# A change to a kernel

A Trainium2 kernel in raw Bass. Each change is traced through the code before it is run; then its result is given, and at the end why.

## The inputs

From the reference program:

~~~python
kernel_name = 'mk_conv_seq_d4_conv_nchw512_r2_7fae48'
~~~

The reference program's inputs, by name, type and shape:

~~~text
x: float32 [4, 256, 32, 32]
L0_conv_Wq: float32 [32, 256]
L0_conv_bq: float32 [32]
L0_conv_Wk: float32 [32, 256]
L0_conv_bk: float32 [32]
L0_conv_Wv: float32 [256, 256]
L0_conv_bv: float32 [256]
L0_conv_gamma: float32 [1]
L1_conv_gn_scale: float32 [256]
L1_conv_gn_bias: float32 [256]
L1_conv_wq: float32 [256, 256]
L1_conv_bq: float32 [256]
L1_conv_wk: float32 [256, 256]
L1_conv_bk: float32 [256]
L1_conv_wv: float32 [256, 256]
L1_conv_bv: float32 [256]
L1_conv_wo: float32 [256, 256]
L1_conv_bo: float32 [256]
L2_conv_ln1_g: float32 [256]
L2_conv_ln1_b: float32 [256]
L2_conv_wq: float32 [256, 256]
L2_conv_wkv: float32 [256, 64]
L2_conv_wo: float32 [256, 256]
L2_conv_ln2_g: float32 [256]
L2_conv_ln2_b: float32 [256]
L2_conv_ff_ln1_g: float32 [256]
L2_conv_ff_ln1_b: float32 [256]
L2_conv_ff_w1: float32 [256, 256]
L2_conv_ff_b1: float32 [256]
L2_conv_ff_ln2_g: float32 [256]
L2_conv_ff_ln2_b: float32 [256]
L2_conv_ff_w2: float32 [256, 256]
L2_conv_ff_b2: float32 [256]
L3_conv_norm_g: float32 [256]
L3_conv_norm_b: float32 [256]
L3_conv_wq: float32 [256, 256]
L3_conv_bq: float32 [256]
L3_conv_wk: float32 [256, 256]
L3_conv_bk: float32 [256]
L3_conv_wv: float32 [256, 256]
L3_conv_bv: float32 [256]
L3_conv_wo: float32 [256, 256]
L3_conv_bo: float32 [256]
~~~

## The kernel

This version passes the check below. Parts that the changes do not touch are left out, as marked.

~~~python
from contextlib import ExitStack
import concourse.bass as bass
from concourse import mybir
F32 = mybir.dt.float32
F32R = mybir.dt.float32r
BF16 = mybir.dt.bfloat16
ALU = mybir.AluOpType
ACT = mybir.ActivationFunctionType
AX_X = mybir.AxisListType.X
P = 128
B, C, N = 4, 256, 1024
CT = C // P
NT = N // P
HALF = 512
NB = N // HALF
TPH = HALF // P
# ... lines 17 to 19 left out
SLOTS = 4
ACC = 3
VECS = ["L0_bv", "L1_g", "L1_b", "L1_bq", "L1_bk", "L1_bv", "L1_bo", "L2_ln1_g", "L2_ln1_b",
# ... lines 23 to 29 stand in the diff
FEED_FORWARD = ("wo", "ln2b", "f1b", "ta", "w1", "f2b", "tg", "w2")
FILLS = ("xt", "xn", "q2", "kv", "vt", "wo", "ta", "w1", "tg", "w2")
LAG = 2
NORM_PIECES = 6
def attention_order(layer):
# ... lines 35 to 41 stand in the diff
            out.append(("s", i + 3))
        if TPH - 1 <= i < NT - 1:
            out.append(("o", 0, i - TPH + 1))
    if layer != "L1":
        out[-2:] = [out[-1], out[-2]]
    last = [("o", 1, i) for i in range(TPH)]
    if layer == "L1":
        last = [("xt", 0), last[0], last[1], ("xn", 0), last[2], ("q2", 0), last[3]]
# ... lines 50 to 53 left out
        hg, ib = blocks[k]
# ... lines 55 to 73 left out
    for k, (hg, ib) in enumerate(blocks):
# ... lines 75 to 100 left out
def ring_units():
    units = []
    last = [-1] * SLOTS
    def add(name, eng, held):
        s = min((s for s in range(SLOTS) if s != ACC or not held), key=lambda s: last[s])
        last[s] = len(units)
        units.append((name, eng, s, (0, 1)))
    def accumulated(name, eng, banks):
        last[ACC] = len(units)
        units.append((name, eng, ACC, banks))
    def attention(l):
        held = False
        for e in attention_order(l):
            held = held or e == ("s", NT - 2)
            if e[0] == "o":
                ct, j0 = divmod(e[2] * TPH, NT)
# ... lines 117 to 125 left out
    for l in ("L1", "L3"):
        if l == "L3":
            held = False
            for e in causal_schedule():
# ... lines 130 to 134 left out
                        accumulated(event_name(e), "act", (0, 1))
                        held = e[1] + 1 < len(causal_blocks())
# ... lines 137 to 144 stand in the diff
    kinds = ("q", "k", "v", "t", "xn", "kv", "ta")
    return [u[0] for u in units if u[0].split(".")[1].rstrip("0123456789") in kinds]
def build(nc, t):
# ... lines 148 to 166 left out
    H_PARTS = 5
# ... lines 168 to 176 left out
    with ExitStack() as ctx:
        def sem(name):
            return ctx.enter_context(nc.semaphore(name))
# ... lines 180 to 189 left out
        def shared(name, shape, at, dtype=F32):
            return place(name, shape, at, dtype)[0]
        def sb(name, shape, dtype=F32):
            tensor, end = place(name, shape, top[0], dtype)
            top[0] = (end + 31) // 32 * 32
            return tensor
        def pair(name, shape, at=None):
            size = 4
            for d in shape[1:]:
                size *= d
            if at is None:
                return sb(f"{name}_hi", shape, F32R), sb(f"{name}_lo", shape, F32R)
            return shared(f"{name}_hi", shape, at, F32R), shared(f"{name}_lo", shape, at + size, F32R)
        KIB = 1024
        r_xin, r_x, r_q, r_k, r_v = region(8), region(8), region(16), region(16), region(16)
# ... lines 205 to 219 stand in the diff
        max_cols = shared("max_cols", [P, 2, TPH, P], r_k + 8 * KIB)
        sums = shared("sums", [P, 2, HALF], r_k + 12 * KIB)
        heads_out = pair("heads_out", [P, HG, N], r_v)
        cprobs = shared("cprobs", [P, 4, 4, HALF], r_t)
        qs = shared("qs", [P, NB, HEADS, HALF], r_t + 32 * KIB, F32R)
# ... lines 225 to 229 left out
        raw_at = [r_t]
        def raw(name, shape):
            tensor, raw_at[0] = place(name, shape, raw_at[0])
            return tensor
        raw_qk0 = raw("raw_qk0", [P, 2, CT, P])
# ... lines 235 to 250 stand in the diff
        wo2, ffw1, ffw2 = pair("wo2", [P, HG, C]), pair("ffw1", [P, CT, C]), pair("ffw2", [P, CT, C])
        bq2, bkv2 = sb("bq2", [P, HG]), sb("bkv2", [P, 1])
        bqk0 = sb("bqk0", [P, 2])
        gamma = sb("gamma", [P, 1])
        ln1_scaled = sb("ln1_scaled", [P, CT])
        vecs = sb("vecs", [P, len(VECS), CT])
        rows = sb("rows", [P, len(ROWS), C])
        consts = sb("consts", [P, 3, P])
        ones = sb("ones", [P, DH])
        half_neg = sb("half_neg", [P, 4])
# ... lines 261 to 266 stand in the diff
        gn_sq, gn_sc, gn_msc, gn_nb = (sb(f"gn_{s}", [P, CT]) for s in ("sq", "sc", "msc", "nb"))
        var_eps, rstd = sb("var_eps", [P, NORMS, 4]), sb("rstd", [P, NORMS, 4])
        ln_stats, ln_mv = sb("ln_stats", [P, NORMS, TPH, 6]), sb("ln_mv", [P, NORMS, TPH, 2])
        part_max = sb("part_max", [P, TPH, 2, 4])
        cmax = sb("cmax", [P, 2, TPH, 4])
# ... lines 272 to 277 left out
        ring = ctx.enter_context(nc.psum_tensor("ring", [P, SLOTS, 2, HALF], F32))
        acc = ring[:, ACC, :, :]
        weights_in = {l: sem(f"weights_in_{l}") for l in ("L0", "L1", "L2", "L3")}
# ... lines 281 to 284 left out
        y_free = sem("y_free")
        ring_filled = sem("ring_filled")
# ... lines 287 to 289 left out
        row_max_ready = sem("row_max_ready")
# ... lines 291 to 293 left out
        h_hi, h_lo = sem("h_hi"), sem("h_lo")
# ... lines 295 to 305 left out
        prep_hi = sem("prep_hi")
# ... lines 307 to 310 left out
        def slot(name):
            return ring[:, where[name][0], :, :]
        def flat(name):
            return slot(name).rearrange("p b n -> p (b n)")
        def wait_read(eng, b, name):
            e = reader[name]
            eng.wait_ge(act_read if e == "act" else dve_read, (b + 1) * total[e] + rank[name])
        def wait_filled(eng, b, name):
            eng.wait_ge(ring_filled, b * U + (number[name] + 1))
        def wait_hi(eng, b, name):
            eng.wait_ge(hi_ready, b * SPLITS + (half_no[name] + 1))
        def vec(name, ct):
            return vecs[:, VECS.index(name), ct:ct + 1]
# ... lines 324 to 328 left out
        ], "L1": [], "L2": [], "L3": []}
        LOADS["L0"].append((bqk0[:, :], t["L0_bqk"]))
        for i in range(2):
# ... lines 332 to 338 stand in the diff
        LOADS["L2"].append((rows[:, :, :], t["rows"].partition_broadcast(P)))
        def wait_loaded(eng, group):
            eng.wait_ge(weights_in[group], 16 * len(LOADS[group]))
        SPLIT = {"L0": [(raw_qk0[:, i, c, :], wqk0, (i, c), 1.0)
                        for i in range(2) for c in range(CT)] + [(raw_v0[:, c, :], wv0, (c,), gamma[:, 0:1])
                                                                  for c in range(CT)], "L2": []}
        for c in range(CT):
            SPLIT["L2"] += [(raw_q2[:, c, :], wq2, (c,), ln1_scaled[:, c:c + 1]),
                            (raw_kv2[:, c, :], wkv2, (c,), vec("L2_ln1_g", c)),
# ... lines 348 to 361 stand in the diff
            x_dram = t["x"].rearrange("b (c p) h w -> b p c (h w)", p=P)
            y_dram = t["out"].rearrange("b (c p) h w -> b p c (h w)", p=P)
            for group, loads in LOADS.items():
                if group == "L3":
# ... lines 366 to 368 left out
            sp.sem_inc(y_free, 1)
            def moves(b):
                for ib in range(NB):
                    sl = slice(ib * HALF, (ib + 1) * HALF)
                    wait_read(sp, b, event_name(("q2", ib)))
                    for a in range(4):
                        for g, src in enumerate((q2[0], q2[0], q2[1])):
                            sp.dma_start(qs[DH * g:DH * (g + 1), ib, a::4, :].bitcast(F32),
                                         src[DH * a:DH * (a + 1), :, sl].bitcast(F32)).then_inc(stack_in[ib][a // 2], 16)
# ... lines 378 to 382 left out
                for ib in range(NB):
                    wait_read(sp, b, f"L3.o{ib}{CT - 1}")
                    sl = slice(ib * HALF, (ib + 1) * HALF)
                    sp.dma_start(y_dram[b][:, :, sl], y[:, :, sl]).then_inc(y_out, 16)
                sp.wait_ge(y_out, b * (16 * NB) + 16 * NB)
                sp.sem_inc(y_free, 1)
            with sp.Fori(0, B - 1) as b:
                wait_read(sp, b, f"L0.o{NB - 1}{CT - 1}")
# ... lines 391 to 423 left out
        def _(pe):
            mm = nc.tensor.matmul
            PASSES = ((0, 0), (0, 1), (1, 0))
            def open_unit(b, name):
                s, banks = where[name]
                before = {}
                for bank in banks:
                    same = [i for i, u in enumerate(units) if u[2] == s and bank in u[3]]
                    earlier = [i for i in same if i < number[name]]
                    i, back = (earlier[-1], 0) if earlier else (same[-1], 1)
                    key = (units[i][1], back)
                    before[key] = max(before.get(key, i), i)
                for (_, back), i in before.items():
                    wait_read(pe, b - back if back else b, units[i][0])
                return slot(name)
            def product(out, terms, first=True, last=True):
                every = [(w[i], m[j]) for w, m in terms for i, j in PASSES]
                for n, (w, m) in enumerate(every):
                    ins = mm(out, w, m, start=first and n == 0, stop=last and n == len(every) - 1)
                return ins
            def output_products(l, out):
                wait_loaded(pe, l)
                for ci in range(CT):
                    for m in range(CT):
                        mm(out[:, ci, 0:C], raws[l, "wv"][:, m, ci * P:(ci + 1) * P], raws[l, "woT"][:, m, :],
# ... lines 449 to 456 stand in the diff
            wait_loaded(pe, "L2")
            out = ring[:, 1, 0, :]
            for hg in range(HG):
                for c in range(CT):
                    mm(out[:, hg:hg + 1], raw_q2[:, c, hg * P:(hg + 1) * P], vec("L2_ln1_b", c),
# ... lines 462 to 471 left out
            def project(b, name, weights, src, sl):
                o = open_unit(b, name)
                for bank, w in enumerate(weights):
                    last = product(o[:, bank, :], [([w(i, c) for i in (0, 1)], [s[:, c, sl] for s in src])
                                                   for c in range(CT)])
                last.then_inc(ring_filled, 1)
            def token_project(b, name, src, w, t0, n=TPH):
                o = open_unit(b, name).rearrange("p b (s c) -> p (b s) c", c=C)
                for i in range(n):
                    sl = slice((t0 + i) * P, (t0 + i + 1) * P)
                    last = product(o[:, i, :], [([s[:, c, sl] for s in src], [u[:, c, :] for u in w])
                                                for c in range(CT)])
                last.then_inc(ring_filled, 1)
            def full_attention(b, l):
                def scores(ti):
                    o = open_unit(b, f"{l}.s{ti}")
                    ts = slice(ti * P, (ti + 1) * P)
                    for hf in range(NB):
                        keys = slice(hf * HALF, (hf + 1) * HALF)
# ... lines 491 to 497 stand in the diff
                    o = open_unit(b, f"{l}.t{ti}").rearrange("p b (s n) -> p (b s) n", n=P)
                    pe.wait_ge(probs_scaled, b * (3 * NT) + FULL_NO[l] * NT + ti + 1)
                    for j in range(NT):
                        last = nc.tensor.transpose(o[:, j, :], probs[:, ti % 2, j * P:(j + 1) * P], ident)
                    last.then_inc(ring_filled, 1)
                def values(ib, quarter):
                    ct, j0 = divmod(quarter * TPH, NT)
                    if j0 == 0:
                        open_unit(b, f"{l}.o{ib}{ct}")
                    last = product(acc[:, ct, :], [([s[:, j, ct * P:(ct + 1) * P] for s in vt],
                                                    [s[:, ib, j, :] for s in probsT])
                                                   for j in range(j0, j0 + TPH)],
# ... lines 510 to 526 stand in the diff
                        _, ib, quarter = e
                        if quarter == 0:
# ... lines 529 to 532 left out
            def token_half(hf):
                return slice(hf * HALF, (hf + 1) * HALF)
            def both(w):
                return [lambda i, c, ms=slice(m * P, (m + 1) * P): w[i][:, c, ms] for m in range(CT)]
            def group_normed(b, l):
# ... lines 538 to 540 left out
                mm(o[:, 0, 0:2 * CT], group_mean, gn_in[:, :, :].rearrange("p c s -> p (c s)"),
                   start=True, stop=True).then_inc(ring_filled, 1)
                pe.wait_ge(h_hi, b * H_PARTS + 2 * n)
# ... lines 544 to 549 left out
                pe.wait_ge(h_lo, b * H_PARTS + 2 * n)
                for m in range(CT):
                    for c in range(CT):
# ... lines 553 to 561 stand in the diff
                if kind not in FILLS:
                    return
                name = event_name(e)
                sl = token_half(hf)
                t0, n = PARTS[hf]
                at = (t0 % TPH) * P
                if kind == "xt":
                    wait_read(pe, b, f"L1.o{hf}{CT - 1}")
# ... lines 570 to 574 left out
                    last.then_inc(ring_filled, 1)
                elif kind in ("xn", "ta", "tg"):
                    if kind == "xn":
                        t0, n = hf * TPH, TPH
                    pe.wait_ge(ln_ready, b * len(ready) + ready.index(e) + 1)
# ... lines 580 to 582 left out
                            last = nc.tensor.transpose(o[:, c, i * P:(i + 1) * P], an[:, t0 + i, c * P:(c + 1) * P],
                                                       ident)
# ... lines 585 to 593 stand in the diff
                    for i in range(TPH):
                        last = nc.tensor.transpose(o[:, 0, i * P:(i + 1) * P],
                                                   an[:, 2 * hf + i // 2, (i % 2) * P:(i % 2 + 1) * P], ident)
                    last.then_inc(ring_filled, 1)
# ... lines 598 to 603 left out
                elif kind == "w2":
# ... lines 605 to 615 left out
                    last.then_inc(ring_filled, 1)
            def causal_layer(b):
                for e in schedule:
# ... lines 619 to 625 left out
                    if e[0] == "max":
                        _, _, ti, _, lo, hi, two = e
# ... lines 628 to 639 left out
                        last.then_inc(ring_filled, 1)
                    elif e[0] == "shift":
# ... lines 642 to 645 left out
                        last.then_inc(ring_filled, 1)
                    elif e[0] == "exp":
# ... lines 648 to 658 left out
                        last.then_inc(ring_filled, 1)
                    else:
# ... lines 661 to 664 left out
                        if jt == 0:
                            open_unit(b, event_name(e))
                            if hg == 0:
                                wait_read(pe, b, f"L2.vt{ib}")
# ... lines 669 to 678 left out
                        if jt == last_jt:
                            last.then_inc(ring_filled, 1)
            with pe.Fori(0, B) as b:
                pe.wait_ge(h_lo, b * H_PARTS + 1)
                for i, name in enumerate(("L0.q", "L0.k")):
# ... lines 684 to 687 left out
                    last.then_inc(ring_filled, 1)
# ... lines 689 to 693 left out
        def _(act):
            A = nc.scalar.activation
            act.wait_ge(prep_vecs, 1)
            for l in SPLIT_ORDER:
                wait_loaded(act, l)
                for src, two, idx, g in SPLIT[l]:
                    A(part(two, 0, idx), src, ACT.Identity, scale=g).then_inc(prep_hi, 1)
# ... lines 701 to 707 stand in the diff
                wait_filled(act, b, name)
                A(dst, flat(name) if src is None else src, ACT.Identity, bias=bias,
                  scale=scale).then_inc(hi_ready, 1)
            def full_attention(b, l):
                def exp(ti):
                    act.wait_ge(row_max_ready, b * (3 * NT) + FULL_NO[l] * NT + ti + 1)
                    if ti >= 2:
                        wait_filled(act, b, f"{l}.t{ti - 2}")
                    A(probs[:, ti % 2, :], flat(f"{l}.s{ti}"), ACT.Exp, bias=neg_max[:, ti:ti + 1],
                      accum_out=row_sum[:, ti:ti + 1]).then_inc(act_read, 1)
                def turned(ti):
                    ts = slice((ti % TPH) * P, (ti % TPH + 1) * P)
# ... lines 720 to 735 stand in the diff
                        exp(ti + 2)
            def pair_hi(b, name, dst, bias):
                wait_filled(act, b, name)
                for m in range(CT):
                    last = A(dst(m), slot(name)[:, m, :], ACT.Identity, bias=bias(m))
                last.then_inc(hi_ready, 1)
            def token_half(hf):
# ... lines 743 to 750 stand in the diff
                for hf in range(NB):
                    for c in range(CT):
                        last = A(h[0][:, c, token_half(hf)], x[:, c, token_half(hf)], ACT.Identity,
# ... lines 754 to 761 stand in the diff
                if kind not in FILLS:
                    return
                name = event_name(e)
                sl = token_half(hf)
                t0, n = PARTS[hf]
                tokens = slice(t0 * P, (t0 + n) * P)
                cols = slice((t0 % TPH) * P, (t0 % TPH + n) * P)
                if kind == "xt":
                    wait_filled(act, b, name)
# ... lines 771 to 777 stand in the diff
                    pair_hi(b, name, lambda m: q2[0][:, m, sl], lambda m: bq2[:, m:m + 1])
                elif kind == "kv":
                    wait_filled(act, b, name)
                    A(an[3 * DH:P, 2 * hf:2 * hf + 2, :].rearrange("p t c -> p (t c)"), slot(name)[3 * DH:P, 0, :],
                      ACT.Identity, bias=bkv2[3 * DH:P, :])
                    hi(b, name, ks[0:3 * DH, sl], slot(name)[0:3 * DH, 0, :], bias=bkv2[0:3 * DH, :])
                elif kind == "tg":
                    wait_filled(act, b, name)
                    for c in range(CT):
                        last = A(gelu[:, c, tokens], slot(name)[:, c, 0:n * P], ACT.Gelu,
                                 scale=vec("L2_f2_g", c), bias=vec("L2_f2_b", c))
# ... lines 789 to 794 left out
            def causal_layer(b):
                for e in schedule:
                    if len(e) == 2 and e[0] != "shift":
                        stage(b, e)
                    elif e[0] == "shift":
                        wait_filled(act, b, event_name(e))
                        nc.scalar.copy(max_rows[:, e[1] % 2, :], slot(event_name(e))[:, 0, :]).then_inc(act_read, 1)
# ... lines 802 to 808 left out
                    elif e[0] == "values" and e[2] == TPH * (blocks[e[1]][1] + 1) - 1:
# ... lines 810 to 813 left out
                        nc.scalar.copy(sums[:, 0:banks, :], acc[:, 0:banks, :]).then_inc(act_read, 1)
            act.wait_ge(x_in, 16)
            nc.scalar.copy(h[0][:, :, :], xin[:, :, :]).then_inc(h_hi, 1)
            with act.Fori(0, B) as b:
# ... lines 818 to 826 left out
                wait_filled(act, b, f"L3.o0{CT - 1}")
                act.wait_ge(x_in, b * 16 + 32)
                nc.scalar.copy(h[0][:, :, :], xin[:, :, :]).then_inc(h_hi, 1)
        @block.vector
        def _(dve):
            steps = [0]
            v = nc.vector
            def then(b, ins):
                steps[0] += 1
                ins.then_inc(dve_step, 1)
                dve.wait_ge(dve_step, b * DVE_STEPS + steps[0])
            def f32(ap):
                return ap.bitcast(F32)
            wait_loaded(dve, "L0")
            for c in range(CT):
                v.tensor_copy(f1b_wide[:, c, :], vec("L2_f1_b", c).broadcast_to([P, P]))
            v.tensor_copy(mask[:, 0, :], ident)
# ... lines 844 to 851 stand in the diff
            count = 0
            for l in SPLIT_ORDER:
                for src, two, idx, g in SPLIT[l]:
                    count += 1
                    dve.wait_ge(prep_hi, count)
                    v.scalar_tensor_tensor(out=part(two, 1, idx), in0=src, scalar=g, in1=f32(part(two, 0, idx)),
                                           op0=ALU.mult, op1=ALU.subtract)
                if l in OUTPUT_PRODUCT:
                    count += 1
                    o = ring[:, OUTPUT_PRODUCT[l][1], :, :]
# ... lines 862 to 868 stand in the diff
            v.tensor_copy(bkv2[:, :], o[:, 2:3])
            v.tensor_tensor(rows[:, 2, :], rows[:, 2, :], o[:, C:2 * C], ALU.add).then_inc(prep_done, 1)
# ... lines 871 to 873 left out
            def lo(b, name, dst, hi, src=None, bias=None, signal=True):
                wait_hi(dve, b, name)
                src = flat(name) if src is None else src
                if bias is None:
                    ins = v.tensor_tensor(dst, src, f32(hi), ALU.subtract)
                else:
                    ins = v.scalar_tensor_tensor(out=dst, in0=src, scalar=bias, in1=f32(hi), op0=ALU.add,
                                                 op1=ALU.subtract)
                if signal:
                    ins.then_inc(dve_read, 1)
            def pair_lo(b, name, dst, hi, bias):
                wait_hi(dve, b, name)
                for m in range(CT):
                    ins = v.scalar_tensor_tensor(out=dst(m), in0=slot(name)[:, m, :], scalar=bias(m), in1=f32(hi(m)),
                                                 op0=ALU.add, op1=ALU.subtract)
                ins.then_inc(dve_read, 1)
            def token_half(hf):
                return slice(hf * HALF, (hf + 1) * HALF)
            def queries_lo(b, l, hf):
# ... lines 893 to 908 stand in the diff
                    v.tensor_scalar(probs[:, ti % 2, :], probs[:, ti % 2, :], row_inv[:, ti:ti + 1],
                                    None, ALU.mult).then_inc(probs_scaled, 1)
                def turned(ti):
                    ts = slice((ti % TPH) * P, (ti % TPH + 1) * P)
                    ap = [s[:, ti // TPH, :, ts] for s in probsT]
                    lo(b, f"{l}.t{ti}", ap[1], ap[0], slot(f"{l}.t{ti}").rearrange("p b (s n) -> p (b s) n", n=P))
# ... lines 915 to 920 stand in the diff
                        wait_read(dve, b, f"{l}.o{ib}{ct}")
                        ins = v.bn_stats(gn_stats[:, ct, ib, :], dst[:, ct, sl])
# ... lines 923 to 944 stand in the diff
                    residual(0, 1)
                    turned(NT - 1)
                else:
                    turned(NT - 1)
# ... lines 949 to 958 left out
            def group_normed(b, l, dst):
# ... lines 960 to 968 left out
                v.tensor_tensor(gn_in[:, :, 1], gn_sq[:, :], var, ALU.add).then_inc(gn_in_ready, 1)
                wait_filled(dve, b, f"{l}.gn")
                v.tensor_copy(gn_out[:, :, :].rearrange("p c s -> p (c s)"),
                              slot(f"{l}.gn")[:, 0, 0:2 * CT]).then_inc(dve_read, 1)
# ... lines 973 to 975 left out
                v.scalar_tensor_tensor(out=var_eps[:, r, 0:CT], in0=gsq, scalar=EPS_GN, in1=gn_sq[:, :],
                                       op0=ALU.add, op1=ALU.subtract).then_inc(var_ready, 1)
# ... lines 978 to 980 left out
                v.tensor_tensor(gn_nb[:, :], vecs[:, VECS.index(f"{l}_b"), :], gn_msc[:, :],
                                ALU.subtract).then_inc(gn_coef_ready, 1)
                dve.wait_ge(gn_coef_ready, b * 2 + n)
                for hf in range(NB):
                    sl = token_half(hf)
                    for c in range(CT):
                        ins = v.tensor_scalar(h_full[:, c, sl], x[:, c, sl], gn_sc[:, c:c + 1], gn_nb[:, c:c + 1],
                                              ALU.mult, ALU.add)
                    then(b, ins)
                    dve.wait_ge(h_hi, b * H_PARTS + 2 * n + hf)
# ... lines 991 to 1000 stand in the diff
                for i in range(n):
                    ins = v.bn_stats(ln_stats[:, r, i, :], src[:, t0 + i, :])
                then(b, ins)
# ... lines 1004 to 1007 left out
                v.tensor_scalar(var_eps[:, r, 0:n], ln_mv[:, r, 0:n, 1], EPS_LN, None, ALU.add).then_inc(var_ready, 1)
                if gain is not None:
                    for i in range(n):
                        ins = v.scalar_tensor_tensor(out=dst[:, t0 + i, :], in0=src[:, t0 + i, :],
# ... lines 1012 to 1014 left out
            def norm_end(b, name, src, t0, n, dst, shift=None):
                r = norm_no[name]
                dve.wait_ge(rstd_ready, b * NORMS + r + 1)
                for i in range(n):
# ... lines 1019 to 1021 left out
                    else:
                        ins = v.scalar_tensor_tensor(out=dst[:, t0 + i, :], in0=src[:, t0 + i, :],
# ... lines 1024 to 1028 left out
            def stage(b, e):
                kind, hf = e
                name = event_name(e)
                sl = token_half(hf)
                t0, n = PARTS[hf]
                ts = slice(t0, t0 + n)
# ... lines 1035 to 1038 left out
                if kind == "xt":
                    if hf == 0:
                        v.memset(ks[3 * DH:3 * DH + 2, :].bitcast(F32), 1.0).then_inc(one_rows, 1)
                    wait_read(dve, b, name)
# ... lines 1043 to 1049 stand in the diff
                elif kind == "kv":
                    kv = slot(name)[:, 0, :]
                    wait_hi(dve, b, name)
                    lo(b, name, ks[DH:2 * DH, sl], ks[DH:2 * DH, sl], kv[DH:2 * DH, :], bias=bkv2[DH:2 * DH, :])
# ... lines 1054 to 1057 left out
                elif kind == "wo":
                    wait_filled(dve, b, name)
                    v.tensor_tensor(xs[:, ts, :], tiles, xs[:, ts, :], ALU.add).then_inc(dve_read, 1)
# ... lines 1061 to 1069 left out
                elif kind == "w1":
                    wait_filled(dve, b, name)
                    v.tensor_tensor(an[:, ts, :], tiles, rows[:, 2, :].unsqueeze(1).broadcast_to([P, n, C]),
                                    ALU.add).then_inc(dve_read, 1)
# ... lines 1074 to 1077 left out
                elif kind == "tg":
                    wait_read(dve, b, name)
                    then(b, v.tensor_copy(act2[0][:, :, cols], gelu[:, :, tokens]))
                    v.tensor_tensor(act2[1][:, :, cols], gelu[:, :, tokens], f32(act2[0][:, :, cols]),
                                    ALU.subtract).then_inc(act2_ready, 1)
# ... lines 1083 to 1089 left out
            def causal_layer(b):
                for e in schedule:
                    if len(e) == 2 and e[0] != "shift":
                        stage(b, e)
                    elif e[0] == "max":
# ... lines 1095 to 1101 left out
                        v.tensor_reduce(cols if ti < TPH else parts[:, ch, :], slot(name)[:, :, 0:n], AX_X,
                                        ALU.max, negate=True).then_inc(dve_read, 1)
                        if ch == 1:
                            wait_read(dve, b, name)
                            ins = v.tensor_tensor(cols, parts[:, 0, :], parts[:, 1, :], ALU.min)
                            if i == TPH - 1 and two == 1:
                                then(b, ins)
                        if e == last_max[kk]:
# ... lines 1110 to 1113 left out
                            v.tensor_tensor(max_cols[:, s, :, 1:P:DH], cmax[:, s, :, :], f32(cmax_hi[:, s, :, :]),
                                            ALU.subtract).then_inc(max_ready, 1)
                    elif e[0] == "norm":
                        _, kk, piece = e
                        hg, ib = blocks[kk]
                        sl = token_half(ib)
# ... lines 1120 to 1131 left out
                        else:
# ... lines 1133 to 1136 left out
                            v.tensor_tensor(heads_out[1][:, hg, to], sums[:, 0, cs], f32(heads_out[0][:, hg, to]),
                                            ALU.subtract).then_inc(out_ready, 1)
            def split_input(arrived, nth):
                dve.wait_ge(x_in, arrived)
                dve.wait_ge(h_hi, nth)
                v.tensor_tensor(h[1][:, :, :], xin[:, :, :], f32(h[0][:, :, :]), ALU.subtract).then_inc(h_lo, 1)
# ... lines 1143 to 1154 left out
def kernel(**inputs):
# ... lines 1156 to 1166 left out
        _np.eye(P, dtype=_np.float32),
# ... lines 1168 to 1170 left out
    arrays = {
# ... lines 1172 to 1180 left out
        "L2_wkv": _np.concatenate([i["L2_conv_wkv"][:, :DH]] * 3 + [i["L2_conv_wkv"][:, DH:]], axis=1),
        "L2_wo": i["L2_conv_wo"],
# ... lines 1183 to 1190 stand in the diff
    nc = _bacc.Bacc("TRN2", target_bir_lowering=False, num_devices=1)
    tensors = {n[:-5]: nc.dram_tensor(n, a.shape, _mybir.dt.from_np(a.dtype), kind="ExternalInput").ap()
               for n, a in arrays.items()}
    tensors["out"] = nc.dram_tensor("out_dram", (B, C, 32, 32), _mybir.dt.float32, kind="ExternalOutput").ap()
# ... lines 1195 to 1197 left out
~~~

## The check

Each version is built for the chip and then run in the instruction-level simulator with its race detector on. The run must end, and the outputs must be finite and agree with the reference within bounds. A version can fail by a data race, a semaphore race, a deadlock, NaN or inf, wrong values, a read of memory that it has not written, or a refusal by the build. The simulator fills memory that was never written with NaN and refuses most reads of bytes that still belong to an earlier tile.

## Change 1, to the kernel above

~~~diff
--- before.py
+++ after.py
@@ -23,7 +23,7 @@
         "L2_f1_g", "L2_f1_b", "L2_f2_g", "L2_f2_b", "L2_b2", "L3_g", "L3_b", "L3_bq", "L3_bk",
         "L3_bv", "L3_bo"]
 ROWS = ["ln2_g", "ln2_b", "ff_b1"]
-DVE_STEPS = 101
+DVE_STEPS = 117
 def causal_blocks():
     return [(0, 0), (1, 0), (0, 1), (1, 1)]
 PARTS = [(0, 4), (4, 2), (6, 2)]
@@ -35,7 +35,7 @@
     if layer == "L0":
         out = [("v", 0), ("s", 0), ("s", 1), ("s", 2), ("v", 1)]
     else:
-        out = [("q", 1), ("s", 0), ("s", 1), ("v", 0), ("s", 2), ("v", 1)]
+        out = [("v", 0), ("v", 1), ("s", 0), ("s", 1), ("q", 1), ("v", 2), ("s", 2), ("v", 3)]
     for i in range(NT):
         out.append(("t", i))
         if i + 3 < NT:
@@ -137,8 +137,7 @@
                 else:
                     add(event_name(e), "act" if e[0] in ("xt", "shift", "exp", "tg", "w2") else "dve", held)
         add(f"{l}.gn", "dve", False)
-        for u in ("q0", "k0", "k1"):
-            add(f"{l}.{u}", "dve", False)
+        add(f"{l}.q0", "dve", False)
         attention(l)
     return units
 def split_units(units):
@@ -205,15 +204,16 @@
         r_p, r_t, r_s = region(8), region(64), region(8)
         xin = shared("xin", [P, CT, N], r_xin)
         x = shared("x", [P, CT, N], r_x)
-        h = pair("h", [P, CT, N], r_t)
-        q, k = pair("q", [P, CT, N], r_q), pair("k", [P, CT, N], r_k)
+        h = pair("h", [P, CT, N], r_k)
+        h2 = pair("h2", [P, CT, N], r_t)
+        q = pair("q", [P, CT, N], r_q)
         qs0 = shared("qs0", [P, N], r_q, F32R)
-        ks0 = shared("ks0", [P, N], r_k, F32R)
+        ks0 = shared("ks0", [P, N], r_q + 4 * KIB, F32R)
         vt = pair("vt", [P, NT, C], r_v)
         probs = shared("probs", [P, 2, N], r_p)
         probsT = pair("probsT", [P, NB, NT, HALF], r_t)
         h_full = shared("h_full", [P, CT, N], r_p)
-        y = shared("y", [P, CT, N], r_k + 8 * KIB)
+        y = x
         q2 = pair("q2", [P, HG, N], r_q)
         ks = shared("ks", [P, N], r_k, F32R)
         max_rows = shared("max_rows", [P, 2, HALF], r_k + 4 * KIB, F32R)
@@ -235,16 +235,16 @@
         raw_v0 = raw("raw_v0", [P, CT, C])
         raws = {}
         for l in ("L1", "L3"):
-            for w in ("wqT", "wkT", "wv", "woT"):
+            for w in ("wq", "wk", "wv", "woT"):
                 raws[l, w] = raw(f"raw_{l}_{w}", [P, CT, C])
         raw_q2, raw_kv2 = raw("raw_q2", [P, CT, C]), raw("raw_kv2", [P, CT, P])
         raw_o2, raw_w1, raw_w2 = raw("raw_o2", [P, HG, C]), raw("raw_w1", [P, CT, C]), raw("raw_w2", [P, CT, C])
         f1b_wide = raw("f1b_wide", [P, CT, P])
         wqk0, wv0 = pair("wqk0", [P, 2, CT, P]), pair("wv0", [P, CT, C])
-        wq, wk, wvo, bqs, bvo = {}, {}, {}, {}, {}
+        wq, wvo, bqs, bvo = {}, {}, {}, {}
         for l in ("L1", "L3"):
-            wq[l], wk[l] = pair(f"{l}_wq", [P, CT, C]), pair(f"{l}_wk", [P, CT, C])
-            wvo[l] = pair(f"{l}_wvo", [P, CT, C])
+            wq[l] = pair(f"{l}_wqk", [P, CT, C])
+            wvo[l] = pair(f"{l}_wvo", [P, CT, C + 2])
             bqs[l] = sb(f"{l}_bqs", [P, CT])
             bvo[l] = sb(f"{l}_bvo", [P, CT])
         wq2, wkv2 = pair("wq2", [P, CT, C]), pair("wkv2", [P, CT, P])
@@ -261,6 +261,8 @@
         mask = sb("mask", [P, 2, P], BF16)
         ident, group_mean, causal = consts[:, 0, :], consts[:, 1, :], consts[:, 2, :]
         v2 = sb("v2", [P, NT, DH])
+        key_bias = sb("key_bias", [P, NT])
+        shift_max = sb("shift_max", [P, NT])
         neg_max, row_sum, row_inv = sb("neg_max", [P, NT]), sb("row_sum", [P, NT]), sb("row_inv", [P, NT])
         gn_stats = sb("gn_stats", [P, CT, 2 * NB, 6])
         gn_mv, gn_in, gn_out = sb("gn_mv", [P, CT, 2]), sb("gn_in", [P, CT, 2]), sb("gn_out", [P, CT, 2])
@@ -332,7 +334,7 @@
             LOADS["L0"].append((raw_qk0[:, i, :, :], t["L0_WqkT"][i].rearrange("(c p) o -> p c o", p=P)))
         LOADS["L2"].append((raw_kv2[:, :, :], t["L2_wkv"].rearrange("(c p) o -> p c o", p=P)))
         for l in ("L1", "L3"):
-            for w in ("wv", "woT", "wqT", "wkT"):
+            for w in ("wv", "woT", "wq", "wk"):
                 LOADS[l].append((raws[l, w][:, :, :], t[f"{l}_{w}"].rearrange("(c p) o -> p c o", p=P)))
         for dst, w in ((raw_q2, "wq"), (raw_w1, "w1"), (raw_o2, "wo"), (raw_w2, "w2")):
             LOADS["L2"].append((dst[:, :, :], t[f"L2_{w}"].rearrange("(c p) o -> p c o", p=P)))
@@ -348,14 +350,15 @@
                             (raw_o2[:, c, :], wo2, (c,), 1.0),
                             (raw_w1[:, c, :], ffw1, (c,), vec("L2_f1_g", c)),
                             (raw_w2[:, c, :], ffw2, (c,), 1.0)]
-        for l in ("L1", "L3"):
-            SPLIT[l] = [(raws[l, "wqT"][:, c, :], wq[l], (c,), C ** -0.5) for c in range(CT)]
-            SPLIT[l] += [(raws[l, "wkT"][:, c, :], wk[l], (c,), 1.0) for c in range(CT)]
+        SPLIT["L1"], SPLIT["L3"] = [], []
         def part(two, which, idx):
             ap = two[which]
             return ap[:, idx[0], idx[1], :] if len(idx) == 2 else ap[:, idx[0], :]
         SPLIT_ORDER = ("L0", "L1", "L2", "L3")
         OUTPUT_PRODUCT = {"L1": (1, ACC), "L3": (3, 0)}
+        QK_BANK = {"L1": 0, "L3": 1}
+        def qk_product(l):
+            return ring[:, 2, QK_BANK[l], :].rearrange("p (c o) -> p c o", o=C)
         block = ctx.enter_context(nc.Block())
         @block.sync
         def _(sp):
@@ -449,8 +452,19 @@
                            start=m == 0, stop=m == CT - 1)
                 for co in range(CT):
                     for m in range(CT):
-                        last = mm(out[:, co, C:C + 1], raws[l, "woT"][:, m, co * P:(co + 1) * P],
-                                  vec(f"{l}_bv", m), start=m == 0, stop=m == CT - 1)
+                        mm(out[:, co, C:C + 1], raws[l, "woT"][:, m, co * P:(co + 1) * P],
+                           vec(f"{l}_bv", m), start=m == 0, stop=m == CT - 1)
+                    for m in range(CT):
+                        mm(out[:, co, C + 1:C + 2], raws[l, "wk"][:, m, co * P:(co + 1) * P],
+                           vec(f"{l}_bq", m), start=m == 0, stop=m == CT - 1)
+                    for m in range(CT):
+                        mm(out[:, co, C + 2:C + 3], raws[l, "wq"][:, m, co * P:(co + 1) * P],
+                           vec(f"{l}_bk", m), start=m == 0, stop=m == CT - 1)
+                out = qk_product(l)
+                for ci in range(CT):
+                    for m in range(CT):
+                        last = mm(out[:, ci, :], raws[l, "wq"][:, m, ci * P:(ci + 1) * P], raws[l, "wk"][:, m, :],
+                                  start=m == 0, stop=m == CT - 1)
                 last.then_inc(prep_mm, 1)
             wait_loaded(pe, "L0")
             output_products("L1", acc)
@@ -491,7 +505,7 @@
                         if l == "L0":
                             last = mm(o[:, hf, :], qs0[0:3 * DH, ts], ks0[0:3 * DH, keys], start=True, stop=True)
                         else:
-                            last = product(o[:, hf, :], [([s[:, c, ts] for s in q], [s[:, c, keys] for s in k])
+                            last = product(o[:, hf, :], [([s[:, c, ts] for s in q], [s[:, c, keys] for s in h])
                                                          for c in range(CT)])
                     last.then_inc(ring_filled, 1)
                 def turn(ti):
@@ -510,17 +524,28 @@
                                    first=j0 == 0, last=j0 + TPH == NT)
                     if j0 + TPH == NT:
                         last.then_inc(ring_filled, 1)
+                def keyed_values(i):
+                    o = open_unit(b, f"{l}.v{i}")
+                    for n in range(2):
+                        ts = slice((2 * i + n) * P, (2 * i + n + 1) * P)
+                        last = product(o[:, n, 0:C + 2], [([s[:, c, ts] for s in h], [u[:, c, :] for u in wvo[l]])
+                                                          for c in range(CT)])
+                    last.then_inc(ring_filled, 1)
                 for e in attention_order(l):
                     if e[0] == "s":
                         if e[1] == 0:
-                            wait_read(pe, b, "L0.k" if l == "L0" else f"{l}.k1")
+                            wait_read(pe, b, "L0.k" if l == "L0" else f"{l}.q0")
+                            if l != "L0":
+                                pe.wait_ge(h_lo, b * H_PARTS + 2 * (1 if l == "L1" else 2) + 1)
                         if e[1] == TPH and l != "L0":
                             wait_read(pe, b, f"{l}.q1")
                         scores(e[1])
                     elif e[0] == "q":
                         project(b, f"{l}.q1", both(wq[l]), h, token_half(1))
+                    elif e[0] == "v" and l == "L0":
+                        token_project(b, f"{l}.v{e[1]}", h, wv0, e[1] * TPH)
                     elif e[0] == "v":
-                        token_project(b, f"{l}.v{e[1]}", h, wv0 if l == "L0" else wvo[l], e[1] * TPH)
+                        keyed_values(e[1])
                     elif e[0] == "t":
                         turn(e[1])
                     elif e[0] == "o":
@@ -553,9 +578,6 @@
                         last = mm(o[:, m, :], wq[l][0][:, c, m * P:(m + 1) * P], h[1][:, c, token_half(0)],
                                   start=False, stop=c == CT - 1)
                 last.then_inc(ring_filled, 1)
-                project(b, f"{l}.k0", both(wk[l]), h, token_half(0))
-                pe.wait_ge(h_lo, b * H_PARTS + 2 * n + 1)
-                project(b, f"{l}.k1", both(wk[l]), h, token_half(1))
                 full_attention(b, l)
             def stage(b, e):
                 kind, hf = e
@@ -585,9 +607,9 @@
                     last.then_inc(ring_filled, 1)
                 elif kind == "q2":
                     wait_read(pe, b, f"L2.xn{hf}")
-                    project(b, name, both(wq2), h, sl)
+                    project(b, name, both(wq2), h2, sl)
                 elif kind == "kv":
-                    project(b, name, [lambda i, c: wkv2[i][:, c, :]], h, sl)
+                    project(b, name, [lambda i, c: wkv2[i][:, c, :]], h2, sl)
                 elif kind == "vt":
                     wait_read(pe, b, f"L2.kv{hf}")
                     o = open_unit(b, name)
@@ -701,7 +723,10 @@
                 if l in OUTPUT_PRODUCT:
                     n, slot_no = OUTPUT_PRODUCT[l]
                     act.wait_ge(prep_mm, n)
-                    nc.scalar.copy(wvo[l][0][:, :, :], ring[:, slot_no, :, 0:C]).then_inc(prep_hi, 1)
+                    nc.scalar.copy(wvo[l][0][:, :, 0:C], ring[:, slot_no, :, 0:C]).then_inc(prep_hi, 1)
+                    A(wvo[l][0][:, :, C:C + 2], ring[:, slot_no, :, C + 2:C + 3].broadcast_to([P, CT, 2]), ACT.Identity,
+                      scale=C ** -0.5).then_inc(prep_hi, 1)
+                    A(wq[l][0][:, :, :], qk_product(l), ACT.Identity, scale=C ** -0.5).then_inc(prep_hi, 1)
             act.wait_ge(prep_done, 1)
             nc.scalar.copy(idle_act[:, :], gamma[:, :]).then_inc(act_read, total["act"])
             def hi(b, name, dst, src=None, bias=0.0, scale=1.0):
@@ -720,16 +745,21 @@
                     hi(b, f"{l}.t{ti}", probsT[0][:, ti // TPH, :, ts],
                        slot(f"{l}.t{ti}").rearrange("p b (s n) -> p (b s) n", n=P))
                 def values_hi(i):
-                    hi(b, f"{l}.v{i}", vt[0][:, i * TPH:(i + 1) * TPH, :].rearrange("p t c -> p (t c)"))
+                    if l == "L0":
+                        hi(b, f"{l}.v{i}", vt[0][:, i * TPH:(i + 1) * TPH, :].rearrange("p t c -> p (t c)"))
+                    else:
+                        hi(b, f"{l}.v{i}", vt[0][:, 2 * i:2 * i + 2, :], slot(f"{l}.v{i}")[:, :, 0:C])
+                values_hi(0)
+                if l != "L0":
+                    values_hi(1)
+                exp(0)
+                exp(1)
                 if l == "L0":
-                    values_hi(0)
+                    values_hi(1)
                 else:
                     queries_hi(b, l, 1)
-                exp(0)
-                exp(1)
-                if l != "L0":
-                    values_hi(0)
-                values_hi(1)
+                    values_hi(2)
+                    values_hi(3)
                 for ti in range(NT):
                     turned(ti)
                     if ti + 2 < NT:
@@ -743,8 +773,6 @@
                 return slice(hf * HALF, (hf + 1) * HALF)
             def queries_hi(b, l, hf):
                 pair_hi(b, f"{l}.q{hf}", lambda m: q[0][:, m, token_half(hf)], lambda m: bqs[l][:, m:m + 1])
-            def keys_hi(b, l, hf):
-                pair_hi(b, f"{l}.k{hf}", lambda m: k[0][:, m, token_half(hf)], lambda m: vec(f"{l}_bk", m))
             def group_normed(b, l):
                 n = 1 if l == "L1" else 2
                 act.wait_ge(gn_coef_ready, b * 2 + n)
@@ -754,8 +782,6 @@
                                  scale=gn_sc[:, c:c + 1], bias=gn_nb[:, c:c + 1])
                     last.then_inc(h_hi, 1)
                 queries_hi(b, l, 0)
-                keys_hi(b, l, 0)
-                keys_hi(b, l, 1)
                 full_attention(b, l)
             def stage(b, e):
                 kind, hf = e
@@ -771,7 +797,7 @@
                     nc.scalar.copy(xs[:, hf * TPH:(hf + 1) * TPH, :].rearrange("p t c -> p (t c)"),
                                    flat(name)).then_inc(act_read, 1)
                 elif kind == "xn":
-                    hi(b, name, h[0][:, :, sl], slot(name))
+                    hi(b, name, h2[0][:, :, sl], slot(name))
                 elif kind == "ta":
                     hi(b, name, hn[0][:, :, cols], slot(name)[:, :, 0:n * P])
                 elif kind == "q2":
@@ -844,8 +870,6 @@
             v.tensor_copy(mask[:, 1, :], causal)
             bv0 = vecs[:, VECS.index("L0_bv"), :]
             v.tensor_scalar(bv0, bv0, gamma[:, 0:1], None, ALU.mult)
-            for l in ("L1", "L3"):
-                v.tensor_scalar(bqs[l][:, :], vecs[:, VECS.index(f"{l}_bq"), :], C ** -0.5, None, ALU.mult)
             v.tensor_scalar(ln1_scaled[:, :], vecs[:, VECS.index("L2_ln1_g"), :], DH ** -0.5, None,
                             ALU.mult).then_inc(prep_vecs, 1)
             dve.wait_ge(prep_vecs, 1)
@@ -862,7 +886,16 @@
                     dve.wait_ge(prep_hi, count)
                     v.tensor_tensor(bvo[l][:, :], o[:, :, C:C + 1].rearrange("p c o -> p (c o)"),
                                     vecs[:, VECS.index(f"{l}_bo"), :], ALU.add)
-                    v.tensor_tensor(wvo[l][1][:, :, :], o[:, :, 0:C], f32(wvo[l][0][:, :, :]), ALU.subtract)
+                    v.tensor_scalar(bqs[l][:, :], o[:, :, C + 1:C + 2].rearrange("p c o -> p (c o)"), C ** -0.5, None,
+                                    ALU.mult)
+                    v.tensor_tensor(wvo[l][1][:, :, 0:C], o[:, :, 0:C], f32(wvo[l][0][:, :, 0:C]), ALU.subtract)
+                    count += 2
+                    dve.wait_ge(prep_hi, count)
+                    v.scalar_tensor_tensor(out=wvo[l][1][:, :, C:C + 2], in0=o[:, :, C + 2:C + 3].broadcast_to([P, CT, 2]),
+                                           scalar=C ** -0.5, in1=f32(wvo[l][0][:, :, C:C + 2]), op0=ALU.mult,
+                                           op1=ALU.subtract)
+                    v.scalar_tensor_tensor(out=wq[l][1][:, :, :], in0=qk_product(l), scalar=C ** -0.5,
+                                           in1=f32(wq[l][0][:, :, :]), op0=ALU.mult, op1=ALU.subtract)
             dve.wait_ge(prep_mm, 3)
             o = ring[:, 1, 0, :]
             v.tensor_scalar(bq2[:, :], o[:, 0:HG], DH ** -0.5, None, ALU.mult)
@@ -893,16 +926,18 @@
                 sl = token_half(hf)
                 pair_lo(b, f"{l}.q{hf}", lambda m: q[1][:, m, sl], lambda m: q[0][:, m, sl],
                         lambda m: bqs[l][:, m:m + 1])
-            def keys_lo(b, l, hf):
-                sl = token_half(hf)
-                pair_lo(b, f"{l}.k{hf}", lambda m: k[1][:, m, sl], lambda m: k[0][:, m, sl],
-                        lambda m: vec(f"{l}_bk", m))
             def full_attention(b, l, base, bias, dst):
                 first = b * (3 * NT) + FULL_NO[l] * NT
                 def row_max(ti):
                     wait_filled(dve, b, f"{l}.s{ti}")
-                    v.tensor_reduce(neg_max[:, ti:ti + 1], flat(f"{l}.s{ti}"), AX_X, ALU.max,
-                                    negate=True).then_inc(row_max_ready, 1)
+                    if l == "L0":
+                        v.tensor_reduce(neg_max[:, ti:ti + 1], flat(f"{l}.s{ti}"), AX_X, ALU.max,
+                                        negate=True).then_inc(row_max_ready, 1)
+                        return
+                    then(b, v.tensor_reduce(shift_max[:, ti:ti + 1], flat(f"{l}.s{ti}"), AX_X, ALU.max, negate=True))
+                    v.scalar_tensor_tensor(out=neg_max[:, ti:ti + 1], in0=shift_max[:, ti:ti + 1],
+                                           scalar=key_bias[:, ti:ti + 1], in1=key_bias[:, ti:ti + 1],
+                                           op0=ALU.subtract, op1=ALU.add).then_inc(row_max_ready, 1)
                 def scale(ti):
                     wait_read(dve, b, f"{l}.s{ti}")
                     then(b, v.reciprocal(row_inv[:, ti:ti + 1], row_sum[:, ti:ti + 1]))
@@ -915,6 +950,8 @@
                 def residual(ib, ct):
                     sl = slice(ib * HALF, (ib + 1) * HALF)
                     wait_filled(dve, b, f"{l}.o{ib}{ct}")
+                    if l == "L0" and ib == 0 and ct == 0:
+                        dve.wait_ge(y_free, b + 1)
                     v.scalar_tensor_tensor(out=dst[:, ct, sl], in0=acc[:, ct, :], scalar=bias(ct),
                                            in1=base[:, ct, sl], op0=ALU.add, op1=ALU.add).then_inc(dve_read, 1)
                     if l == "L0":
@@ -923,22 +960,32 @@
                         if ib == NB - 1 and ct == CT - 1:
                             then(b, ins)
                 def values_lo(i):
-                    ap = [s[:, i * TPH:(i + 1) * TPH, :].rearrange("p t c -> p (t c)") for s in vt]
-                    lo(b, f"{l}.v{i}", ap[1], ap[0])
+                    if l == "L0":
+                        ap = [s[:, i * TPH:(i + 1) * TPH, :].rearrange("p t c -> p (t c)") for s in vt]
+                        lo(b, f"{l}.v{i}", ap[1], ap[0])
+                        return
+                    o = slot(f"{l}.v{i}")
+                    wait_filled(dve, b, f"{l}.v{i}")
+                    v.tensor_copy(key_bias[:, 2 * i:2 * i + 2], o[:, :, C:C + 1].rearrange("p t o -> p (t o)"))
+                    lo(b, f"{l}.v{i}", vt[1][:, 2 * i:2 * i + 2, :], vt[0][:, 2 * i:2 * i + 2, :], o[:, :, 0:C])
                 if l != "L0":
-                    queries_lo(b, l, 1)
+                    values_lo(0)
+                    values_lo(1)
                 row_max(0)
                 row_max(1)
                 for ti in range(NT):
                     scale(ti)
                     if ti:
                         turned(ti - 1)
+                    elif l == "L0":
+                        values_lo(0)
                     else:
-                        values_lo(0)
+                        queries_lo(b, l, 1)
+                        values_lo(2)
                     if ti + 2 < NT:
                         row_max(ti + 2)
                     if ti == 0:
-                        values_lo(1)
+                        values_lo(1 if l == "L0" else 3)
                     if ti == TPH + 1:
                         residual(0, 0)
                 if l == "L1":
@@ -991,10 +1038,6 @@
                     v.tensor_tensor(h[1][:, :, sl], h_full[:, :, sl], f32(h[0][:, :, sl]),
                                     ALU.subtract).then_inc(h_lo, 1)
                 queries_lo(b, l, 0)
-                if l == "L1":
-                    dve.wait_ge(y_free, b + 1)
-                keys_lo(b, l, 0)
-                keys_lo(b, l, 1)
                 full_attention(b, l, x, lambda ct: bvo[l][:, ct:ct + 1], dst)
             def norm_start(b, name, src, t0, n, dst=None, gain=None):
                 r = norm_no[name]
@@ -1043,7 +1086,7 @@
                     norm_start(b, f"L2.ln1.{hf}", xs, hf * TPH, TPH)
                     norm_end(b, f"L2.ln1.{hf}", xs, hf * TPH, TPH, an)
                 elif kind == "xn":
-                    lo(b, name, h[1][:, :, sl], h[0][:, :, sl], slot(name))
+                    lo(b, name, h2[1][:, :, sl], h2[0][:, :, sl], slot(name))
                 elif kind == "q2":
                     pair_lo(b, name, lambda m: q2[1][:, m, sl], lambda m: q2[0][:, m, sl],
                             lambda m: bq2[:, m:m + 1])
@@ -1183,8 +1226,8 @@
         "L2_w1": i["L2_conv_ff_w1"], "L2_w2": i["L2_conv_ff_w2"],
     }
     for l in ("L1", "L3"):
-        arrays[f"{l}_wqT"] = i[f"{l}_conv_wq"].T
-        arrays[f"{l}_wkT"] = i[f"{l}_conv_wk"].T
+        arrays[f"{l}_wq"] = i[f"{l}_conv_wq"]
+        arrays[f"{l}_wk"] = i[f"{l}_conv_wk"]
         arrays[f"{l}_wv"] = i[f"{l}_conv_wv"]
         arrays[f"{l}_woT"] = i[f"{l}_conv_wo"].T
     arrays = {f"{n}_dram": _np.ascontiguousarray(a) for n, a in arrays.items()}
~~~

### Trace

1. The diff in order:
- `DVE_STEPS` 101→117.
- L1/L3 order becomes v0 v1 s0 s1 q1 v2 s2 v3.
- The ring loses units k0, k1 and q1's old place.
- `h` moves to `r_k`, `h2` is new at `r_t`, `ks0` moves to `r_q + 4 * KIB`, `y = x`, and `k` is gone.
- Raws become `wq`/`wk` untransposed, `wk` pairs go, and `wvo` gets C+2 columns.
- New `key_bias` and `shift_max`.
- SPLIT for L1/L3 is emptied, and `qk_product` uses ring slot 2, bank 0 or 1.
- PE prep adds columns C+1, C+2 and the QK product.
- Scores use `h` as keys, and `keyed_values` is new. The `h_lo` wait moves.
- ACT and DVE prep, `values_hi`/`values_lo` and `row_max` change. `y_free` moves to L0's residual.
- L2 uses `h2`. The host arrays drop `.T`.

2. DVE step count. `then(b, v.tensor_reduce(shift_max...` runs for 8 tiles in L1 and 8 in L3, and no removed line called `then`. 101+16=117, which matches.

3. Algebra. Do the weights fit? `mm(out[:, ci, :], raws[l, "wq"][:, m, ci*P:...], raws[l, "wk"][:, m, :]` contracts over output channels, giving Wq^T·Wk with rows the query's input channel. As `lhsT` it yields a query vector in key-input space, to be dotted with `h`. Column C+1 is Wk^T·bq, which scaled becomes `bqs`. Column C+2 is Wq^T·bk, a term constant per query row, and softmax drops it. `row_max` computes (shift_max − key_bias) + key_bias, which is −max up to rounding, and `row_sum` normalises that away. Values stay right.

4. Prep counters. ACT now increments `prep_hi` three times per product (copy, two-column A, wq A). DVE does `count += 1`, waits, then `count += 2`, waits. For L1 the lists add nothing, so the counts stay aligned. `prep_mm` is still incremented once per product, on the last QK matmul; matmuls complete in order, as the Trainium skill's TensorE page states. `wait_loaded(pe, l)` covers wq and wk, and the vectors belong to the loads the PE awaits at L0.

5. PSUM in prep. Both `ci` groups share one bank of slot 2, but each group closes before the next `start`, and a start clears bits, not data. L3's product goes to bank 1 while ACT and DVE may be reading bank 0: separate banks. In `keyed_values`, 258 columns fit a 512-column bank, and the width is even.

6. Moved `h` against `ks`, `max_rows`, `max_cols`, `sums` in `r_k`. In L1 the last PE reads of `h` are s7 and v3. `v.memset(ks[...` follows `turned(NT - 1)`, whose `wait_hi` is for t7, which PE issues after s7. For L3, `h` is rewritten after `gn_coef_ready`, which needs the finished x, hence every causal value, score and sum. For the next batch, ACT copies `h[0]` only after `wait_filled(act, b, f"L3.o0{CT - 1}")`; PE issues that after s7. Ordered.

7. `h2` at `r_t` occupies 16 KiB: the ib=0 part of the high `probsT`. The `xn` stage follows all of o0, while o1 reads from 16 KiB upward. `ks0` at `r_q + 4 * KIB` meets `q`, `q2` and `hn`, whose reads precede the next L0.k fill.

8. `y = x`. L3's residual is elementwise in place. The old reader of x is the output DMA; the next writer is L0's residual(0,0), which now has `dve.wait_ge(y_free, b + 1)`. `y_free` starts at 1 and gains 1 after each batch's `y_out`. Batch 1 waits for 2, given after batch 0's store. SP's next-batch waits come later, so there is no cycle.

9. Half ordering. v0 and v1 read tokens 0 to 511, already covered by `h_lo >= b*H_PARTS + 2n`. s0 needs all keys and waits for 2n+1; q1, v2 and v3 come later. `wait_read` of q0 covers `q`.

10. Does o(0,0) see v2 and v3? The lines at its head are left out. `values` needs turned tiles through t3, and DVE runs values_lo(2) and values_lo(3) within ti=0, before turned(0). Any wait for a turned tile on `dve_read` therefore covers them.

11. Read order and deadlock. DVE order: q0, v0, v1, q1, v2, v3, t0, which equals PE's dve units; ACT's hi order is the same. With slots rotating a..d: gn a, q0 b, v0 c, v1 d, s0 a, s1 b, q1 c, v2 d, s2 a, v3 b, t0 c, s3 d. s2 waits for exp(0), which needs only row_max(0) after v0 and v1. v3 waits for exp(1). t0 waits for q1's read and scale(0). Each prerequisite lies earlier, so no cycle forms.

12. `key_bias` on one queue. The copy precedes `lo`, and row_max(0) reads it after a waited reduction. The skill's VectorE page warns of stale same-engine reads without a wait; here the `then` wait stands between them, and `shift_max` has it directly. Tiles 4 to 7 are written in ti=0 and read from ti=2.

13. Do ACT and DVE read one bank together? Yes: `wait_filled(dve, ...)` then `v.tensor_copy(key_bias..., o[:, :, C:C + 1]...)` is not ordered with ACT's `hi` of the same slot. In prep, DVE reads `o` after one `prep_hi` while ACT reads columns C+2. The skill's PSUM page says that on the chip two engines reading the same bank and quadrant can collide. Both sides are reads, so no bytes conflict; slot reuse is still guarded, because `lo` waits for `hi` before `dve_read`. Whether the check's detector counts read against read is not settled by the printed lines.

14. Space: removing the `wk` pairs frees 8 KiB, and the additions are tens of bytes. Operands: each new DVE instruction has one PSUM tensor at most, and the writes to SBUF are fp32 or fp32r as before.

15. Weighing: data ordering, counts and values close. The riskiest access is the `key_bias` read of `o` beside ACT's read; the reuse of the slot is closed by `lo`'s `wait_hi` and `dve_read`. The remaining risk is a bank conflict between two readers, possible but not a conflicting access to data. The forecast leans to a pass.

Verdict before the run: it passes the check (chance of passing: 64 in 100).

### Result

The version failed with a data race.

~~~text
PsumBankConflict: PSUM bank conflict (core 0): DVE READ(ring) and the earlier Activation READ(ring) both use PSUM bank 6, partitions 0-31, and nothing orders them: the earlier instruction is Activation instruction #8 and engine DVE is only synchronized with Activation instructions through #7.
Prior Instruction I-3157 : ACT Activation out=[dt.float32r@L1_wvo_hi_103_set+256:[[516, 128], [258, 2], [1, 2]]] in=[dt.float32@ring_set+3330:[[4096, 128], [512, 2], [0, 2]], 0, 0.0625, 0] func=ActivationFunctionType.Identity  update:S[prep_hi]++1
Current Instruction I-3831 : DVE TensorTensor wait:S[prep_hi]>=7 out=[dt.float32@L1_bvo_106_set:[[2, 128], [1, 2]]] in=[dt.float32@ring_set+3328:[[4096, 128], [512, 2]], dt.float32@vecs_128_set+12:[[40, 128], [1, 2]]] op=AluOpType.add 
~~~

## Trying a fix

Step 13 found this overlap. `prep_hi>=7` follows six L0 splits and the copy; Activation #8 still reads column `C + 2` of bank 6. DVE must wait for all three, at 9. The same slip stands in `values_lo`: `key_bias` is copied after `wait_filled` only, beside ACT's `hi`.

~~~diff
--- before.py
+++ after.py
@@ -882,5 +882,5 @@
                                            op0=ALU.mult, op1=ALU.subtract)
                 if l in OUTPUT_PRODUCT:
-                    count += 1
+                    count += 3
                     o = ring[:, OUTPUT_PRODUCT[l][1], :, :]
                     dve.wait_ge(prep_hi, count)
@@ -890,6 +890,4 @@
                                     ALU.mult)
                     v.tensor_tensor(wvo[l][1][:, :, 0:C], o[:, :, 0:C], f32(wvo[l][0][:, :, 0:C]), ALU.subtract)
-                    count += 2
-                    dve.wait_ge(prep_hi, count)
                     v.scalar_tensor_tensor(out=wvo[l][1][:, :, C:C + 2], in0=o[:, :, C + 2:C + 3].broadcast_to([P, CT, 2]),
                                            scalar=C ** -0.5, in1=f32(wvo[l][0][:, :, C:C + 2]), op0=ALU.mult,
@@ -966,5 +964,5 @@
                         return
                     o = slot(f"{l}.v{i}")
-                    wait_filled(dve, b, f"{l}.v{i}")
+                    wait_hi(dve, b, f"{l}.v{i}")
                     v.tensor_copy(key_bias[:, 2 * i:2 * i + 2], o[:, :, C:C + 1].rearrange("p t o -> p (t o)"))
                     lo(b, f"{l}.v{i}", vt[1][:, 2 * i:2 * i + 2, :], vt[0][:, 2 * i:2 * i + 2, :], o[:, :, 0:C])
~~~

DVE now starts on each product after ACT's third increment, so no ACT read of those banks remains open, and L3 uses slot 0 and the other QK bank. The total of `prep_hi` is unchanged. In `values_lo` the wait is the one that `lo` makes anyway, so no new cycle arises. The remaining risk is an overlap of the moved `h`, `h2` or `ks0` with tensors placed in left-out lines, which the first fault may have hidden. Chance of passing: 77 in 100.

The patched version passed the check.

The run confirms that the reported race is gone and that the check finds no other in the patched version, which was not run on a chip. By the printed code the `values_lo` read was a second unordered pair that the first report may have hidden. The patch orders it in the same run, and no run tested that hunk alone. The patch cures the fault, but "DVE must wait for all three, at 9" is too strong: 8 covers the bank 6 reads, and the ninth increment matters only for `qk_product`. It gives up overlap of those reads with ACT's `wq` activation.

## Why change 1 failed

The rule: ScalarE and VectorE accesses to the same PSUM bank and quadrant must be ordered, even when both only read. The message applies it, and the Trainium skill's PSUM page states it.

Before the change, the single counted wait followed ACT's one read per product, and `lo` began with `wait_hi`.

A run on the chip can be harmed: the page says that colliding readers mostly get wrong data. Whether the two reads overlap in time in this kernel was not measured.

The trace in hindsight. Step 13 found both places, then closed them with "Both sides are reads, so no bytes conflict". That took two reads in one bank to be harmless to data, although the page that it cites says otherwise. The printed check does not say whether its race detector counts two reads, so step 13 was right to call that unsettled; the run settles it. Step 15's "not a conflicting access to data" and its lean to a pass were wrong.

Step 4 recounted the increments but tested only that the totals agree, not which ACT reads the first wait leaves outstanding. Step 14's "tens of bytes" is low: the four `wvo` tensors each grow 16 bytes and `key_bias` with `shift_max` takes 64, so 128 before rounding; harmless. The patched version orders the second site of step 13 too, with `wait_hi`.

To carry over. When a change gives ACT an extra read of a PSUM bank that DVE also reads, check that every ACT read of that bank and quadrant is ordered before or after each DVE access to it, since two reads there conflict as well.
